# Relational GNN layer with residual layer norm in raw Bass: load waits, SP turn semaphore, and placement of DVE register loads

A Trainium2 kernel in raw Bass, reviewed for correctness before it was run.

## The reference

~~~python
import numpy as np
import jax
import jax.numpy as jnp
def _softmax(x, axis=-1):
    return jax.nn.softmax(x, axis=axis)
def _gelu(x):
    return jax.nn.gelu(x, approximate=True)
def _silu(x):
    return jax.nn.silu(x)
def _sigmoid(x):
    return jax.nn.sigmoid(x)
def _layernorm(x, axis=-1, eps=1e-05):
    m = jnp.mean(x, axis=axis, keepdims=True)
    v = jnp.var(x, axis=axis, keepdims=True)
    return (x - m) / jnp.sqrt(v + eps)
def _scatter_add(tgt, idx, src, axis=0):
    return tgt.at[idx].add(src)
def _segment_sum(src, seg, n):
    return jax.ops.segment_sum(src, seg, n)
kernel_name = 'mk_gnn_resnorm_d1_gnn_r8_0c96a6'
def setup_inputs(seed: int=0):
    np.random.seed(seed)
    _w = jnp.asarray
    def _rec_inputs():
        import jax
        import jax.numpy as jnp
        _gk = jax.random.key(seed)
        x = -0.0006008 + 1.001 * jax.random.normal(jax.random.fold_in(_gk, 1), (6250, 128), jnp.float32)
        src = jax.random.randint(jax.random.fold_in(_gk, 2), (200000,), 0, 6250, jnp.int32)
        dst = jax.random.randint(jax.random.fold_in(_gk, 3), (200000,), 0, 6250, jnp.int32)
        _o = jnp.argsort(dst, stable=True)
        src = src[_o]
        dst = dst[_o]
        edge_type_65 = jax.random.randint(jax.random.fold_in(_gk, 12), (200000,), 0, 65, jnp.int32)
        return (x, src, dst, edge_type_65)
    x, src, dst, edge_type_65 = _rec_inputs()
    def _L0_gnn_setup():
        import jax, jax.numpy as jnp
        import numpy as np
        EPS = 1e-05
        key = jax.random.key(seed)
        ks = jax.random.split(key, 10)
        N, E, F_IN, F_OUT, R = (2500, 80000, 128, 128, 65)
        x = jax.random.normal(ks[0], (N, F_IN), dtype=jnp.float32)
        edge_index = jax.random.randint(ks[1], (2, E), 0, N, dtype=jnp.int64)
        edge_type = jax.random.randint(ks[2], (E,), 0, R, dtype=jnp.int64)
        s = 1.0 / np.sqrt(F_IN)
        W_rel = jax.random.normal(ks[3], (R, F_IN, F_OUT), dtype=jnp.float32) * s
        W_root = jax.random.normal(ks[4], (F_IN, F_OUT), dtype=jnp.float32) * s
        bias = jax.random.normal(ks[5], (F_OUT,), dtype=jnp.float32) * s
        W_res = jax.random.normal(ks[6], (F_IN, F_OUT), dtype=jnp.float32) * s
        b_res = jax.random.normal(ks[7], (F_OUT,), dtype=jnp.float32) * s
        gamma = jnp.ones((F_OUT,), dtype=jnp.float32)
        beta = jnp.zeros((F_OUT,), dtype=jnp.float32)
        return {'x': x, 'edge_index': edge_index, 'edge_type': edge_type, 'W_rel': W_rel, 'W_root': W_root, 'bias': bias, 'W_res': W_res, 'b_res': b_res, 'gamma': gamma, 'beta': beta}
    _L0_gnn_all = _L0_gnn_setup()
    _L0_gnn_in = {k: v for k, v in _L0_gnn_all.items() if k in ('W_rel', 'W_root', 'bias', 'W_res', 'b_res', 'gamma', 'beta')}
    del _L0_gnn_all
    return {'x': x, 'src': src, 'dst': dst, 'edge_type_65': edge_type_65, 'L0_gnn_W_rel': _L0_gnn_in['W_rel'], 'L0_gnn_W_root': _L0_gnn_in['W_root'], 'L0_gnn_bias': _L0_gnn_in['bias'], 'L0_gnn_W_res': _L0_gnn_in['W_res'], 'L0_gnn_b_res': _L0_gnn_in['b_res'], 'L0_gnn_gamma': _L0_gnn_in['gamma'], 'L0_gnn_beta': _L0_gnn_in['beta']}
def reference(x, src, dst, edge_type_65, L0_gnn_W_rel, L0_gnn_W_root, L0_gnn_bias, L0_gnn_W_res, L0_gnn_b_res, L0_gnn_gamma, L0_gnn_beta):
    import jax
    import jax.numpy as jnp
    def _L0_gnn_ref(x, edge_index, edge_type, W_rel, W_root, bias, W_res, b_res, gamma, beta):
        import jax, jax.numpy as jnp
        import numpy as np
        EPS = 1e-05
        N, F_in = x.shape
        R = W_rel.shape[0]
        src, dst = (edge_index[0], edge_index[1])
        seg = dst * R + edge_type
        msrc = x[src]
        sums = jax.ops.segment_sum(msrc, seg, num_segments=N * R).reshape(N, R, F_in)
        cnt = jax.ops.segment_sum(jnp.ones_like(seg, dtype=x.dtype), seg, num_segments=N * R).reshape(N, R, 1)
        agg = sums / jnp.maximum(cnt, 1.0)
        conv = jnp.einsum('nri,rio->no', agg, W_rel) + x @ W_root + bias
        h = conv + x @ W_res + b_res
        mean = h.mean(axis=0)
        var = jnp.mean(jnp.square(h - mean), axis=0)
        h = (h - mean) * jax.lax.rsqrt(var + EPS) * gamma + beta
        return jax.nn.relu(h)
    edge_index = jnp.stack([src, dst])
    x = _layernorm(x + _L0_gnn_ref(x, edge_index, edge_type_65, L0_gnn_W_rel, L0_gnn_W_root, L0_gnn_bias, L0_gnn_W_res, L0_gnn_b_res, L0_gnn_gamma, L0_gnn_beta), axis=-1)
    return x
_drawn_inputs = setup_inputs
def setup_inputs(seed=0):
    import zlib
    import numpy as np
    out = dict(_drawn_inputs(seed))
    spreads = {'L0_gnn_gamma': (1.0, 0.2), 'L0_gnn_beta': (0.0, 0.1)}
    factors = {}
    for name, (base, spread) in spreads.items():
        noise = np.random.default_rng([zlib.crc32(name.encode()), seed]).standard_normal(out[name].shape)
        drawn = base * np.exp(spread * noise) if base else spread * noise
        out[name] = jnp.asarray(drawn.astype(out[name].dtype))
    for name, factor in factors.items():
        out[name] = (out[name] * factor).astype(out[name].dtype)
    return out
~~~

## The kernel before

This version failed with a semaphore race:

~~~text
SemaphoreRace: The program ends on core 0 but no engine of the core is ordered after these semaphore increments. Wait for each on core 0 before the program ends (a plain Pool drain also waits for Pool's own DMAs):
  semaphore $100 loaded_src: SP (I-60) (incremented it to 32)
~~~

~~~python
from contextlib import ExitStack
import concourse.bass as bass
from concourse import mybir
import numpy as np
F32 = mybir.dt.float32
BF16 = mybir.dt.bfloat16
I32 = mybir.dt.int32
ALU = mybir.AluOpType
ACT = mybir.ActivationFunctionType
AX = mybir.AxisListType
P = 128
CH = 16
WIN = 80
GE = P * CH
RPM = 4
EPS = 1e-5
def ceil_div(a, b):
    return -(-a // b)
def gnn(nc, x, src, dst, et, w_rel, w_root, bias, w_res, b_res, gamma, beta, out):
    N, F = x.shape
    E = src.shape[0]
    R = w_rel.shape[0]
    assert F == P and w_rel.shape[1] == P and w_rel.shape[2] == P
    NT = ceil_div(N, P)
    NLAST = N - (NT - 1) * P
    G = ceil_div(E, GE)
    ELAST = E - (G - 1) * GE
    PLAST = ELAST // CH
    assert ELAST % CH == 0 and G % 2 == 0 and NT % 2 == 1 and G == 2 * NT
    PASSES = ceil_div(N, WIN)
    NPIECE = R // RPM
    assert R == NPIECE * RPM + 1 and NPIECE % 4 == 0
    HC = N + WIN
    assert HC >= NT * P
    BG = 7
    NB = NT // BG
    assert NB * BG == NT and NB >= 2
    BNC = 250
    assert N % BNC == 0
    ytab = nc.dram_tensor("ytab", (NT * P * R, F), F32, kind="Internal").ap()
    etpad = nc.dram_tensor("etpad", (G * GE,), BF16, kind="Internal").ap()
    ytab_tiles = ytab.rearrange("(t p r) f -> t p (r f)", p=P, r=R)
    etpad_rows = etpad.rearrange("(g e) -> g e", e=GE)
    with ExitStack() as ctx:
        def sb(name, shape, dt):
            return ctx.enter_context(nc.sbuf_tensor(name, shape, dt))
        def pb(name, shape, dt):
            return ctx.enter_context(nc.psum_tensor(name, shape, dt))
        def sem(name):
            return ctx.enter_context(nc.semaphore(name))
        wall = sb("wall", [P, R * F], F32)
        stage = sb("stage", [P, 2, R * F], F32)
        H = sb("H", [P, HC], F32)
        CT = sb("CT", [R, HC], F32)
        srcs = sb("srcs", [P, G * CH], I32)
        dsts = sb("dsts", [P, G * CH], I32)
        ets = sb("ets", [P, G * CH], I32)
        et16 = sb("et16", [P, G * CH], BF16)
        drow = sb("drow", [1, G], F32)
        basec = sb("basec", [P, G], F32)
        passb = sb("passb", [P, PASSES], F32)
        dloc2 = sb("dloc2", [P, 2, CH], F32)
        onehot_n = sb("onehot_n", [P, CH, WIN], BF16)
        onehot_r = sb("onehot_r", [P, CH, R], BF16)
        idx = [sb(f"idx{s}", [P, CH], I32) for s in range(2)]
        etb = sb("etb", [R, 2, GE], BF16)
        rel1h = sb("rel1h", [R, 2, GE], BF16)
        wts = sb("wts", [P, 2, CH, WIN], F32)
        cf = sb("cf", [R, 4, WIN], F32)
        cinv = sb("cinv", [R, 2, 3, WIN], BF16)
        xt_in = sb("xt_in", [P, 2, F], F32)
        xT = [sb(f"xT{s}", [P, P], F32) for s in range(2)]
        wroot = sb("wroot", [P, F], F32)
        wres = sb("wres", [P, F], F32)
        ident = sb("ident", [P, P], F32)
        ones = sb("ones", [P, P], F32)
        iota_n = sb("iota_n", [P, WIN], F32)
        iota_r = sb("iota_r", [P, R], F32)
        pidx = sb("pidx", [P, 1], F32)
        cols = sb("cols", [P, 16], F32)
        flag = sb("flag", [1, 1], I32)
        bst = sb("bst", [P, N // BNC, 6], F32)
        ys = [stage[:, s, 0:CH * F].rearrange("p (k f) -> p k f", f=F) for s in range(2)]
        xin = [stage[:, s, 2 * BG * F:3 * BG * F].rearrange("p (t f) -> p t f", f=F) for s in range(2)]
        zo = [stage[:, s, 3 * BG * F:4 * BG * F].rearrange("p (t f) -> p t f", f=F) for s in range(2)]
        oo = [stage[:, s, 4 * BG * F:5 * BG * F].rearrange("p (t f) -> p t f", f=F) for s in range(2)]
        lst = [stage[:, s, 6 * BG * F:6 * BG * F + BG * 6].rearrange("p (t c) -> p t c", c=6) for s in range(2)]
        lmv = [stage[:, s, 6 * BG * F + 64:6 * BG * F + 64 + BG * 2].rearrange("p (t c) -> p t c", c=2)
               for s in range(2)]
        lrs = [stage[:, s, 6 * BG * F + 96:6 * BG * F + 96 + 3 * BG].rearrange("p (c t) -> p c t", c=3)
               for s in range(2)]
        B_BIAS, B_RES, GAM, BET, BSUM, MX, MN, BAD, MV, STD, SCL, SHF = 0, 1, 2, 3, 4, 5, 6, 7, 8, 10, 11, 12
        bank = [pb(f"bank{i}", [P, 512], F32) for i in range(4)]
        root_ps = pb("root_ps", [P, 512], F32)
        tr_ps = pb("tr_ps", [P, 512], F32)
        acc_ps = [pb(f"acc_ps{i}", [P, 512], F32) for i in range(2)]
        loaded = {n: sem("loaded_" + n) for n in ("src", "dst", "et", "wrel", "small")}
        padded = sem("padded")
        pads_in = sem("pads_in")
        consts = sem("consts")
        et16_done = sem("et16_done")
        etpad_in_dram = sem("etpad_in_dram")
        base_row = sem("base_row")
        base_ps = sem("base_ps")
        bad_rdy = sem("bad_rdy")
        bad_ps = sem("bad_ps")
        flag_rdy = sem("flag_rdy")
        dve_step = sem("dve_step")
        x_in = [sem(f"x_in{s}") for s in range(2)]
        xT_ps = sem("xT_ps")
        xT_rdy = sem("xT_rdy")
        piece_ps = sem("piece_ps")
        piece_out = sem("piece_out")
        root_done = sem("root_done")
        root_out = sem("root_out")
        tab_out = [sem(f"tab_out{s}") for s in range(2)]
        oh_rdy = sem("oh_rdy")
        cnt_ps = sem("cnt_ps")
        cnt_add = sem("cnt_add")
        cnt_step = sem("cnt_step")
        etb_in = [sem(f"etb_in{s}") for s in range(2)]
        idx_rdy = sem("idx_rdy")
        prep_step = sem("prep_step")
        rel_rdy = sem("rel_rdy")
        look_ps = sem("look_ps")
        wts_rdy = sem("wts_rdy")
        pool_turn = sem("pool_turn")
        gathered = [sem(f"gathered{s}") for s in range(2)]
        msg_ps = sem("msg_ps")
        msg_add = sem("msg_add")
        norm_rdy = sem("norm_rdy")
        std_rdy = sem("std_rdy")
        relu_rdy = sem("relu_rdy")
        tr_done = sem("tr_done")
        z_add = sem("z_add")
        fin_step = sem("fin_step")
        lv_rdy = sem("lv_rdy")
        lstd_rdy = sem("lstd_rdy")
        o_rdy = sem("o_rdy")
        xr_in = [sem(f"xr_in{s}") for s in range(2)]
        o_out = [sem(f"o_out{s}") for s in range(2)]
        block = ctx.enter_context(nc.Block())
        NC_SMALL = 7
        def col(c, n=1):
            return cols[:, c:c + n]
        def colvec(v):
            return v.rearrange("(p a) -> p a", a=1)
        def grp(t, g):
            return t[:, bass.ds(g * CH, CH)]
        def both_paths(eng, fast, general):
            eng.wait_ge(flag_rdy, 1)
            bad = eng.value_load(flag[0:1, 0:1], min_val=0, max_val=P)
            with eng.If(bad == 0):
                fast()
            with eng.Else():
                general()
        def general_passes(eng, one_pass, before_pass):
            with eng.Fori(0, PASSES) as p:
                one_pass(p)
                before_pass(p)
        @block.sync
        def _(sp):
            for n, t, v in (("dst", dsts, dst), ("et", ets, et), ("src", srcs, src)):
                full = v[0:(G - 1) * GE].rearrange("(g p k) -> p g k", p=P, k=CH)
                sp.dma_start(t[:, 0:(G - 1) * CH].rearrange("p (g k) -> p g k", k=CH), full).then_inc(loaded[n], 16)
                sp.wait_ge(padded, 2)
                sp.dma_start(t[0:PLAST, (G - 1) * CH:G * CH],
                             v[(G - 1) * GE:E].rearrange("(p k) -> p k", k=CH)).then_inc(loaded[n], 16)
            def load_x(i, s):
                sp.dma_start(xt_in[:, s, :], x[bass.ds(i * P, P), :]).then_inc(x_in[s], 16)
            load_x(0, 0)
            sp.dma_start(wroot[:], w_root).then_inc(loaded["small"], 16)
            sp.dma_start(wres[:], w_res).then_inc(loaded["small"], 16)
            for c, v in ((B_BIAS, bias), (B_RES, b_res), (GAM, gamma), (BET, beta)):
                sp.dma_start(col(c), colvec(v)).then_inc(loaded["small"], 16)
            sp.dma_start(wall[:].rearrange("p (r f) -> p r f", f=F),
                         w_rel.rearrange("r p f -> p r f")).then_inc(loaded["wrel"], 16)
            sp.wait_ge(et16_done, 1)
            sp.dma_start(etpad.rearrange("(g p k) -> p g k", p=P, k=CH),
                         et16[:].rearrange("p (g k) -> p g k", k=CH)).then_inc(etpad_in_dram, 16)
            load_x(1, 1)
            def store_tile(i, s):
                sp.wait_ge(piece_out, (i + 1) * NPIECE)
                sp.wait_ge(root_out, i + 1)
                sp.dma_start(ytab_tiles[bass.ds(i, 1), :, :].rearrange("t p c -> (t p) c"), stage[:, s, :]).then_inc(tab_out[s], 16)
            with sp.Fori(0, (NT - 3) // 2) as j:
                for s in range(2):
                    i = 2 * j + s
                    sp.wait_ge(xT_ps, i + 1)
                    load_x(i + 2, s)
                    store_tile(i, s)
            for i in range(NT - 3, NT):
                if i + 2 < NT - 1:
                    sp.wait_ge(xT_ps, i + 1)
                    load_x(i + 2, i % 2)
                elif i + 2 == NT - 1:
                    sp.wait_ge(xT_ps, i + 1)
                    sp.wait_ge(padded, 3)
                    sp.dma_start(xt_in[0:NLAST, i % 2, :], x[i * P + 2 * P:N, :]).then_inc(x_in[i % 2], 16)
                store_tile(i, i % 2)
            sp.wait_ge(etpad_in_dram, 16)
            def load_etb(p, g, s, first):
                if not first:
                    sp.wait_ge(rel_rdy, p * G + g - 1)
                sp.dma_start(etb[:, s, :], etpad_rows[bass.ds(g, 1), :].partition_broadcast(R) if False else
                             etpad_rows[bass.ds(g, 1), :].to_broadcast([R, GE])).then_inc(etb_in[s], 16)
            def etb_pass(p):
                for s in range(2):
                    load_etb(p, s, s, True)
                with sp.Fori(1, G // 2) as j:
                    for s in range(2):
                        load_etb(p, 2 * j + s, s, False)
            def general_after(p):
                sp.wait_ge(msg_add, (p + 1) * G)
            both_paths(sp, lambda: etb_pass(0), lambda: general_passes(sp, etb_pass, general_after))
            def rows(t, b, n):
                return t[bass.ds(b * BG * P, n * P), :].rearrange("(t p) f -> p t f", p=P)
            def load_res(b, s):
                if isinstance(b, int) and b == NB - 1:
                    sp.dma_start(xin[s][:, 0:BG - 1, :], rows(x, b, BG - 1)).then_inc(xr_in[s], 16)
                    sp.dma_start(xin[s][0:NLAST, BG - 1, :], x[(NT - 1) * P:N, :]).then_inc(xr_in[s], 16)
                else:
                    sp.dma_start(xin[s], rows(x, b, BG)).then_inc(xr_in[s], 16)
            sp.wait_ge(norm_rdy, 1)
            load_res(0, 0)
            load_res(1, 1)
            for b in range(NB):
                s = b % 2
                sp.wait_ge(o_rdy, b + 1)
                if b < NB - 1:
                    sp.dma_start(rows(out, b, BG), oo[s]).then_inc(o_out[s], 16)
                    if b + 2 < NB:
                        load_res(b + 2, s)
                else:
                    sp.dma_start(rows(out, b, BG - 1), oo[s][:, 0:BG - 1, :]).then_inc(o_out[s], 16)
                    sp.dma_start(out[(NT - 1) * P:N, :], oo[s][0:NLAST, BG - 1, :]).then_inc(o_out[s], 16)
            sp.wait_ge(o_out[(NB - 1) % 2], 16 * ((NB + 1) // 2 + 1))
            sp.wait_ge(o_out[NB % 2], 16 * (NB // 2))
        @block.gpsimd
        def _(pool):
            nc.gpsimd.memset(ets[:, (G - 1) * CH:G * CH], -1).then_inc(padded, 1)
            nc.gpsimd.memset(srcs[:, (G - 1) * CH:G * CH], 1).then_inc(padded, 1)
            pool.dma_start(dsts[PLAST:P, (G - 1) * CH:G * CH],
                           dst[E - CH:E].rearrange("(a k) -> a k", a=1).to_broadcast([P - PLAST, CH])).then_inc(pads_in, 16)
            nc.gpsimd.memset(ones[:], 1.0).then_inc(consts, 1)
            pool.wait_ge(consts, 1)
            nc.gpsimd.affine_select(out=ident[:], in_=ones[:], compare_op=ALU.is_equal, fill=0.0, base=0,
                                    pattern=[[-1, P]], channel_multiplier=1).then_inc(consts, 1)
            nc.gpsimd.iota(iota_n[:], [[1, WIN]], base=0, channel_multiplier=0,
                           allow_small_or_imprecise_dtypes=True).then_inc(consts, 1)
            nc.gpsimd.iota(iota_r[:], [[1, R]], base=0, channel_multiplier=0,
                           allow_small_or_imprecise_dtypes=True).then_inc(consts, 1)
            nc.gpsimd.iota(pidx[:], [[1, 1]], base=0, channel_multiplier=1,
                           allow_small_or_imprecise_dtypes=True).then_inc(consts, 1)
            nc.gpsimd.iota(passb[:], [[WIN, PASSES]], base=0, channel_multiplier=0,
                           allow_small_or_imprecise_dtypes=True).then_inc(consts, 1)
            nc.gpsimd.memset(CT[:], 0.0).then_inc(consts, 1)
            nc.gpsimd.memset(H[:, NT * P:HC], 0.0).then_inc(consts, 1)
            pool.wait_ge(xT_ps, NT - 2)
            nc.gpsimd.memset(xt_in[:, (NT - 1) % 2, :], 0.0).then_inc(padded, 1)
            for s in range(2):
                pool.wait_ge(tab_out[s], 16 * ((NT + 1 - s) // 2))
            def gather(p, g, s, first):
                pool.wait_ge(idx_rdy, p * G + g + 1)
                if not first:
                    pool.wait_ge(msg_ps, p * G + g - 1)
                pool.sem_inc(pool_turn)
                for k in range(CH):
                    pool.indirect_dma_start(
                        out=ys[s][:, k, :], out_offset=None, in_=ytab,
                        in_offset=bass.IndirectOffsetOnAxis(ap=idx[s][:, k:k + 1], axis=0)).then_inc(gathered[s], 16)
            def gather_pass(p):
                for s in range(2):
                    gather(p, s, s, True)
                with pool.Fori(1, G // 2) as j:
                    for s in range(2):
                        gather(p, 2 * j + s, s, False)
            def general_after(p):
                pool.wait_ge(msg_add, (p + 1) * G)
                pool.sem_inc(pool_turn)
            both_paths(pool, lambda: gather_pass(0), lambda: general_passes(pool, gather_pass, general_after))
        @block.tensor
        def _(pe):
            pe.wait_ge(base_row, 1)
            pe.wait_ge(consts, 2)
            nc.tensor.matmul(tr_ps[:, 256:256 + G], ones[0:1, :], drow[:], start=True, stop=True).then_inc(base_ps, 1)
            pe.wait_ge(bad_rdy, 1)
            nc.tensor.matmul(tr_ps[0:1, 384:385], col(BAD), ones[:, 0:1], start=True, stop=True).then_inc(bad_ps, 1)
            pe.wait_ge(flag_rdy, 1)
            def transpose_x(i, s, first, last):
                pe.wait_ge(x_in[s], 8 * (i - s) + 16)
                if not first:
                    pe.wait_ge(xT_rdy, i)
                nc.tensor.transpose(tr_ps[:, 0:P], xt_in[:, s, :], ident[:]).then_inc(xT_ps, 1)
            def table_tile(i, s, first, last):
                if not last:
                    transpose_x(i + 1, 1 - s, False, False)
                pe.wait_ge(xT_rdy, i + 1)
                for q in range(NPIECE):
                    if not (first and q < 4):
                        pe.wait_ge(piece_out, i * NPIECE + q - 3)
                    nc.tensor.matmul(bank[q % 4][:], xT[s][:], wall[:, q * 512:(q + 1) * 512],
                                     start=True, stop=True).then_inc(piece_ps, 1)
                    if q == 7:
                        if not first:
                            pe.wait_ge(root_out, i)
                        nc.tensor.matmul(root_ps[:, P:2 * P], xT[s][:], wall[:, NPIECE * 512:],
                                         start=True, stop=True)
                        nc.tensor.matmul(root_ps[:, 0:P], wroot[:], xT[s][:], start=True, stop=False)
                        nc.tensor.matmul(root_ps[:, 0:P], wres[:], xT[s][:], start=False,
                                         stop=True).then_inc(root_done, 1)
            def count_group(p, g, first):
                pe.wait_ge(oh_rdy, p * G + g + 1)
                if not first:
                    pe.wait_ge(cnt_add, p * G + g)
                for k in range(CH):
                    ins = nc.tensor.matmul(acc_ps[0][0:R, 0:WIN], onehot_r[:, k, :], onehot_n[:, k, :],
                                           start=(k == 0), stop=(k == CH - 1))
                ins.then_inc(cnt_ps, 1)
            pe.wait_ge(loaded["small"], 16 * (NC_SMALL - 1))
            pe.wait_ge(loaded["wrel"], 16)
            transpose_x(0, 0, True, False)
            def table_and_counts():
                table_tile(0, 0, True, False)
                count_group(0, 0, True)
                count_group(0, 1, False)
                with pe.Fori(0, (NT - 3) // 2) as j:
                    for u in (1, 2):
                        i = 2 * j + u
                        table_tile(i, u % 2, False, False)
                        count_group(0, 2 * i, False)
                        count_group(0, 2 * i + 1, False)
                for i in (NT - 2, NT - 1):
                    table_tile(i, i % 2, False, i == NT - 1)
                    count_group(0, 2 * i, False)
                    count_group(0, 2 * i + 1, False)
            def count_pass(p):
                count_group(p, 0, True)
                with pe.Fori(1, G) as g:
                    count_group(p, g, False)
            def count_after(p):
                pe.wait_ge(cnt_add, (p + 1) * G)
            def table_then_counts():
                table_tile(0, 0, True, False)
                with pe.Fori(0, (NT - 3) // 2) as j:
                    for u in (1, 2):
                        table_tile(2 * j + u, u % 2, False, False)
                for i in (NT - 2, NT - 1):
                    table_tile(i, i % 2, False, i == NT - 1)
                general_passes(pe, count_pass, count_after)
            def lookup(p, g, s, first):
                pe.wait_ge(rel_rdy, p * G + g + 1)
                rel = rel1h[:, s, :].rearrange("r (p k) -> r k p", k=CH)
                for b in range(4):
                    if not first:
                        pe.wait_ge(wts_rdy, (p * G + g - 1) * CH + 4 * b + 4)
                    for k in range(4 * b, 4 * b + 4):
                        for part in range(3):
                            ins = nc.tensor.matmul(bank[b][:, (k - 4 * b) * WIN:(k - 4 * b + 1) * WIN],
                                                   rel[:, k, :], cinv[:, s, part, :],
                                                   start=(part == 0), stop=(part == 2))
                    ins.then_inc(look_ps, 1)
            def messages(p, g, s, first2):
                pe.wait_ge(gathered[s], (p * (G // 2) + (g - s) // 2 + 1) * 16 * CH if not isinstance(g, int)
                           else p * (G // 2) * 16 * CH + (g // 2 + 1) * 16 * CH)
                if not first2:
                    pe.wait_ge(msg_add, p * G + g - 1)
                for k in range(CH):
                    pe.wait_ge(wts_rdy, (p * G + g) * CH + k + 1)
                    ins = nc.tensor.matmul(acc_ps[s][:, 0:WIN], ys[s][:, k, :], wts[:, s, k, :],
                                           start=(k == 0), stop=(k == CH - 1))
                ins.then_inc(msg_ps, 1)
            def message_pass(p):
                for g in range(2):
                    lookup(p, g, g, g == 0)
                    messages(p, g, g, True)
                with pe.Fori(1, G // 2) as j:
                    for s in range(2):
                        lookup(p, 2 * j + s, s, False)
                        messages(p, 2 * j + s, s, False)
            def general_after(p):
                pe.wait_ge(msg_add, (p + 1) * G)
            def fast():
                table_and_counts()
                pe.wait_ge(piece_out, NT * NPIECE)
                message_pass(0)
            def general():
                table_then_counts()
                pe.wait_ge(piece_out, NT * NPIECE)
                general_passes(pe, message_pass, general_after)
            both_paths(pe, fast, general)
            for b in range(NB):
                pe.wait_ge(relu_rdy, b + 1)
                for t in range(BG):
                    i = b * BG + t
                    if i >= 4:
                        pe.wait_ge(z_add, i - 3)
                    nc.tensor.transpose(bank[i % 4][:, 0:P], H[:, i * P:(i + 1) * P],
                                        ident[:]).then_inc(tr_done, 1)
        @block.scalar
        def _(act):
            def tile(i, s, first2):
                act.wait_ge(xT_ps, i + 1)
                nc.scalar.activation(xT[s][:], tr_ps[:, 0:P], ACT.Copy).then_inc(xT_rdy, 1)
                if not first2:
                    act.wait_ge(tab_out[s], 8 * (i - s))
                for q in range(NPIECE):
                    act.wait_ge(piece_ps, i * NPIECE + q + 1)
                    nc.scalar.activation(stage[:, s, q * 512:(q + 1) * 512], bank[q % 4][:],
                                         ACT.Copy).then_inc(piece_out, 1)
                act.wait_ge(root_done, i + 1)
                nc.scalar.activation(H[:, bass.ds(i * P, P)], root_ps[:, 0:P], ACT.Identity, bias=col(BSUM))
                nc.scalar.activation(stage[:, s, NPIECE * 512:], root_ps[:, P:2 * P],
                                     ACT.Copy).then_inc(root_out, 1)
            act.wait_ge(base_ps, 1)
            act.wait_ge(dve_step, 2)
            tile(0, 0, True)
            tile(1, 1, True)
            with act.Fori(1, NT // 2) as j:
                for s in range(2):
                    tile(2 * j + s, s, False)
            tile(NT - 1, 0, False)
            act.wait_ge(norm_rdy, 1)
            nc.scalar.activation(col(STD), col(STD), ACT.Sqrt).then_inc(std_rdy, 1)
            act.wait_ge(norm_rdy, 2)
            for b in range(NB):
                h = H[:, b * BG * P:(b + 1) * BG * P]
                nc.scalar.activation(h, h, ACT.Relu, bias=col(SHF), scale=col(SCL)).then_inc(relu_rdy, 1)
                if b >= 1:
                    act.wait_ge(lv_rdy, b)
                    nc.scalar.activation(lrs[(b - 1) % 2][:, 1, :], lrs[(b - 1) % 2][:, 0, :],
                                         ACT.Sqrt).then_inc(lstd_rdy, 1)
            act.wait_ge(lv_rdy, NB)
            nc.scalar.activation(lrs[(NB - 1) % 2][:, 1, :], lrs[(NB - 1) % 2][:, 0, :],
                                 ACT.Sqrt).then_inc(lstd_rdy, 1)
        @block.vector
        def _(dve):
            dve.wait_ge(loaded["small"], 16 * (NC_SMALL - 1))
            nc.vector.tensor_tensor(col(BSUM), col(B_BIAS), col(B_RES), ALU.add).then_inc(dve_step, 1)
            dve.wait_ge(loaded["dst"], 32)
            dve.wait_ge(pads_in, 16)
            nc.vector.tensor_copy(drow[:], dsts[0:1, :].rearrange("p (g k) -> p g k", k=CH)[:, :, 0]
                                  ).then_inc(base_row, 1)
            dve.wait_ge(base_ps, 1)
            nc.vector.tensor_copy(basec[:], tr_ps[:, 256:256 + G]).then_inc(dve_step, 1)
            dve.wait_ge(dve_step, 2)
            local = stage[:, 0, 0:G * CH].rearrange("p (g k) -> p g k", k=CH)
            nc.vector.tensor_tensor(local, dsts[:].rearrange("p (g k) -> p g k", k=CH),
                                    basec[:].rearrange("p (g a) -> p g a", a=1).to_broadcast([P, G, CH]),
                                    ALU.subtract).then_inc(dve_step, 1)
            dve.wait_ge(dve_step, 3)
            nc.vector.tensor_reduce(col(MX), stage[:, 0, 0:G * CH], AX.X, ALU.max).then_inc(dve_step, 1)
            nc.vector.tensor_reduce(col(MN), stage[:, 0, 0:G * CH], AX.X, ALU.min).then_inc(dve_step, 1)
            dve.wait_ge(dve_step, 5)
            nc.vector.tensor_scalar(col(MX), col(MX), float(WIN - 1), None, ALU.is_gt).then_inc(dve_step, 1)
            dve.wait_ge(dve_step, 6)
            nc.vector.scalar_tensor_tensor(out=col(BAD), in0=col(MN), scalar=0.0, in1=col(MX), op0=ALU.is_lt,
                                           op1=ALU.max).then_inc(bad_rdy, 1)
            dve.wait_ge(bad_ps, 1)
            nc.vector.tensor_copy(flag[:], tr_ps[0:1, 384:385]).then_inc(flag_rdy, 1)
            dve.wait_ge(loaded["et"], 32)
            nc.vector.tensor_copy(et16[:], ets[:]).then_inc(et16_done, 1)
            dve.wait_ge(consts, 8)
            def bcast_k(t2, n):
                return t2.rearrange("p (k a) -> p k a", a=1).to_broadcast([t2.shape[0], CH, n])
            def bcast_n(t2, n):
                return t2.rearrange("p (a n) -> p a n", a=1).to_broadcast([t2.shape[0], CH, n])
            def local_dst(g, slot, base_col):
                return nc.vector.tensor_tensor(dloc2[:, slot, :], grp(dsts, g), base_col.to_broadcast([P, CH]),
                                               ALU.subtract)
            def count_build(p, g, base_col, first):
                if not first:
                    dve.wait_ge(cnt_ps, p * G + g)
                local_dst(g, 0, base_col).then_inc(cnt_step, 1)
                nc.vector.tensor_tensor(onehot_r[:], bcast_n(iota_r[:], R), bcast_k(grp(ets, g), R),
                                        ALU.is_equal).then_inc(cnt_step, 1)
                dve.wait_ge(cnt_step, (p * G + g) * 2 + 2)
                nc.vector.tensor_tensor(onehot_n[:], bcast_n(iota_n[:], WIN), bcast_k(dloc2[:, 0, :], WIN),
                                        ALU.is_equal).then_inc(oh_rdy, 1)
            def count_sum(p, g, base):
                dve.wait_ge(cnt_ps, p * G + g + 1)
                w = CT[:, bass.ds(base, WIN)]
                nc.vector.tensor_tensor(w, w, acc_ps[0][0:R, 0:WIN], ALU.add).then_inc(cnt_add, 1)
            def fast_base(g):
                return dve.value_load(dsts[0:1, bass.ds(g * CH, 1)], min_val=0, max_val=N - 1)
            def fast_col(g):
                return basec[:, bass.ds(g, 1)]
            def count_one(p, g, base_of, col_of, first):
                count_build(p, g, col_of(g), first)
                count_sum(p, g, base_of(g))
            def count_pass(p, base_of, col_of):
                count_one(p, 0, base_of, col_of, True)
                with dve.Fori(1, G) as g:
                    dve.wait_ge(cnt_add, p * G + g)
                    count_one(p, g, base_of, col_of, False)
            NPREP = 7
            def prepare(p, g, s, first2, base_of, col_of):
                n = (p * G + g) * NPREP
                if not first2:
                    dve.wait_ge(msg_ps, p * G + g - 1)
                nc.vector.scalar_tensor_tensor(out=idx[s][:], in0=grp(srcs, g), scalar=float(R), in1=grp(ets, g),
                                               op0=ALU.mult, op1=ALU.add).then_inc(idx_rdy, 1)
                local_dst(g, s, col_of(g)).then_inc(prep_step, 1)
                nc.vector.tensor_scalar(cf[:, 0, :], CT[:, bass.ds(base_of(g), WIN)], 1.0, None,
                                        ALU.max).then_inc(prep_step, 1)
                dve.wait_ge(prep_step, n + 2)
                nc.vector.reciprocal(cf[:, 1, :], cf[:, 0, :]).then_inc(prep_step, 1)
                dve.wait_ge(prep_step, n + 3)
                nc.vector.tensor_copy(cinv[:, s, 0, :], cf[:, 1, :]).then_inc(prep_step, 1)
                dve.wait_ge(prep_step, n + 4)
                nc.vector.tensor_tensor(cf[:, 2, :], cf[:, 1, :], cinv[:, s, 0, :], ALU.subtract
                                        ).then_inc(prep_step, 1)
                dve.wait_ge(prep_step, n + 5)
                nc.vector.tensor_copy(cinv[:, s, 1, :], cf[:, 2, :]).then_inc(prep_step, 1)
                dve.wait_ge(prep_step, n + 6)
                nc.vector.tensor_tensor(cinv[:, s, 2, :], cf[:, 2, :], cinv[:, s, 1, :], ALU.subtract
                                        ).then_inc(prep_step, 1)
                if isinstance(g, int):
                    dve.wait_ge(etb_in[s], p * (G // 2) * 16 + (g // 2 + 1) * 16)
                else:
                    dve.wait_ge(etb_in[s], (p * (G // 2) + (g - s) // 2 + 1) * 16)
                dve.wait_ge(prep_step, n + 7)
                nc.vector.tensor_scalar(rel1h[:, s, :], etb[:, s, :], pidx[0:R, :], None,
                                        ALU.is_equal).then_inc(rel_rdy, 1)
            def weigh(p, g, s):
                for k in range(CH):
                    if k % 4 == 0:
                        dve.wait_ge(look_ps, (p * G + g) * 4 + k // 4 + 1)
                    nc.vector.scalar_tensor_tensor(
                        out=wts[:, s, k, :], in0=iota_n[:], scalar=dloc2[:, s, k:k + 1],
                        in1=bank[k // 4][:, (k % 4) * WIN:(k % 4 + 1) * WIN],
                        op0=ALU.is_equal, op1=ALU.mult).then_inc(wts_rdy, 1)
            def add_messages(p, g, s, base_of):
                dve.wait_ge(msg_ps, p * G + g + 1)
                w = H[:, bass.ds(base_of(g), WIN)]
                nc.vector.tensor_tensor(w, w, acc_ps[s][:, 0:WIN], ALU.add).then_inc(msg_add, 1)
            def message_pass(p, base_of, col_of):
                prepare(p, 0, 0, True, base_of, col_of)
                prepare(p, 1, 1, True, base_of, col_of)
                weigh(p, 0, 0)
                add_messages(p, 0, 0, base_of)
                with dve.Fori(0, (G - 2) // 2) as j:
                    for u in (1, 2):
                        g = 2 * j + u
                        prepare(p, g + 1, (u + 1) % 2, False, base_of, col_of)
                        weigh(p, g, u % 2)
                        dve.wait_ge(msg_add, p * G + g)
                        add_messages(p, g, u % 2, base_of)
                weigh(p, G - 1, 1)
                dve.wait_ge(msg_add, p * G + G - 1)
                add_messages(p, G - 1, 1, base_of)
            def fast():
                count_pass(0, fast_base, fast_col)
                dve.wait_ge(cnt_add, G)
                dve.wait_ge(root_out, NT)
                message_pass(0, fast_base, fast_col)
            def general():
                def bases(p):
                    return lambda g: p * WIN, lambda g: passb[:, bass.ds(p, 1)]
                general_passes(dve, lambda p: count_pass(p, *bases(p)), lambda p: dve.wait_ge(cnt_add, (p + 1) * G))
                dve.wait_ge(root_out, NT)
                general_passes(dve, lambda p: message_pass(p, *bases(p)), lambda p: dve.wait_ge(msg_add, (p + 1) * G))
            both_paths(dve, fast, general)
            dve.wait_ge(msg_add, G)
            k0 = 6
            for c in range(N // BNC):
                nc.vector.bn_stats(bst[:, c, :], H[:, c * BNC:(c + 1) * BNC]).then_inc(dve_step, 1)
            k0 += N // BNC
            dve.wait_ge(dve_step, k0)
            nc.vector.bn_aggr(col(MV, 2), bst[:].rearrange("p c s -> p (c s)")).then_inc(dve_step, 1)
            dve.wait_ge(dve_step, k0 + 1)
            nc.vector.tensor_scalar(col(STD), col(MV + 1), EPS, None, ALU.add).then_inc(norm_rdy, 1)
            dve.wait_ge(std_rdy, 1)
            nc.vector.reciprocal(col(SCL), col(STD)).then_inc(dve_step, 1)
            dve.wait_ge(dve_step, k0 + 2)
            nc.vector.tensor_tensor(col(SCL), col(SCL), col(GAM), ALU.mult).then_inc(dve_step, 1)
            dve.wait_ge(dve_step, k0 + 3)
            nc.vector.tensor_tensor(col(SHF), col(MV), col(SCL), ALU.mult).then_inc(dve_step, 1)
            dve.wait_ge(dve_step, k0 + 4)
            nc.vector.tensor_tensor(col(SHF), col(BET), col(SHF), ALU.subtract).then_inc(norm_rdy, 1)
            def begin(b):
                s = b % 2
                dve.wait_ge(xr_in[s], 16 * (b // 2 + 1) + (16 if b == NB - 1 else 0))
                for t in range(BG):
                    i = b * BG + t
                    n = NLAST if i == NT - 1 else P
                    dve.wait_ge(tr_done, i + 1)
                    nc.vector.tensor_tensor(zo[s][0:n, t, :], xin[s][0:n, t, :], bank[i % 4][0:n, 0:P],
                                            ALU.add).then_inc(z_add, 1)
                for t in range(BG):
                    i = b * BG + t
                    n = NLAST if i == NT - 1 else P
                    dve.wait_ge(z_add, i + 1)
                    nc.vector.bn_stats(lst[s][0:n, t, :], zo[s][0:n, t, :]).then_inc(fin_step, 1)
                for t in range(BG):
                    n = NLAST if b * BG + t == NT - 1 else P
                    dve.wait_ge(fin_step, step[0] + t + 1)
                    nc.vector.bn_aggr(lmv[s][0:n, t, :], lst[s][0:n, t, :]).then_inc(fin_step, 1)
                step[0] += 2 * BG
                dve.wait_ge(fin_step, step[0])
                nc.vector.tensor_scalar(lrs[s][:, 0, :], lmv[s][:, :, 1], EPS, None, ALU.add).then_inc(lv_rdy, 1)
            def end(b):
                s = b % 2
                dve.wait_ge(lstd_rdy, b + 1)
                nc.vector.reciprocal(lrs[s][:, 2, :], lrs[s][:, 1, :]).then_inc(fin_step, 1)
                step[0] += 1
                dve.wait_ge(fin_step, step[0])
                if b >= 2:
                    dve.wait_ge(o_out[s], 16 * (b // 2))
                for t in range(BG):
                    n = NLAST if b * BG + t == NT - 1 else P
                    ins = nc.vector.tensor_scalar(oo[s][0:n, t, :], zo[s][0:n, t, :], lmv[s][0:n, t, 0:1],
                                                  lrs[s][0:n, 2, t:t + 1], ALU.subtract, ALU.mult)
                ins.then_inc(o_rdy, 1)
            step = [0]
            nc.vector.memset(lmv[(NB - 1) % 2], 1.0).then_inc(fin_step, 1)
            step[0] += 1
            dve.wait_ge(fin_step, 1)
            begin(0)
            for b in range(1, NB):
                begin(b)
                end(b - 1)
            end(NB - 1)
_INS = ['x', 'src', 'dst', 'edge_type_65', 'L0_gnn_W_rel', 'L0_gnn_W_root', 'L0_gnn_bias', 'L0_gnn_W_res',
        'L0_gnn_b_res', 'L0_gnn_gamma', 'L0_gnn_beta']
def kernel(**inputs):
    import numpy as _np
    import concourse.bacc as _bacc
    from concourse import mybir as _mybir
    from concourse.bass_utils import run_bass_kernel_spmd as _run
    nc = _bacc.Bacc("TRN2", target_bir_lowering=False, num_devices=1)
    arrays, args = {}, []
    for name in _INS:
        a = _np.ascontiguousarray(inputs[name])
        arrays[f"in_{name}_dram"] = a
        args.append(nc.dram_tensor(f"in_{name}_dram", a.shape, _mybir.dt.from_np(a.dtype), kind="ExternalInput").ap())
    args.append(nc.dram_tensor("out_0_dram", inputs["x"].shape, _mybir.dt.float32, kind="ExternalOutput").ap())
    gnn(nc, *args)
    r = _run(nc, [arrays], core_ids=[0])
    return r.results[0]["out_0_dram"]
~~~

## The change

The edit makes an engine wait for the source-index load, whose completion nothing consumed, by adding a wait on `loaded["src"]` in the DVE prelude. It gives SP a turn semaphore, as Pool already has, incremented between computed waits and the DMAs that follow them. It also reads each group's base node into a register ahead of the waits in `count_one`, `prepare` and `add_messages`. The arithmetic and the schedule of groups, tiles and passes stay the same.

~~~diff
--- before.py
+++ after.py
@@ -124,8 +124,9 @@
         rel_rdy = sem("rel_rdy")
         look_ps = sem("look_ps")
         wts_rdy = sem("wts_rdy")
         pool_turn = sem("pool_turn")
+        sp_turn = sem("sp_turn")
         gathered = [sem(f"gathered{s}") for s in range(2)]
         msg_ps = sem("msg_ps")
         msg_add = sem("msg_add")
         norm_rdy = sem("norm_rdy")
@@ -181,13 +182,15 @@
             load_x(1, 1)
             def store_tile(i, s):
                 sp.wait_ge(piece_out, (i + 1) * NPIECE)
                 sp.wait_ge(root_out, i + 1)
+                sp.sem_inc(sp_turn)
                 sp.dma_start(ytab_tiles[bass.ds(i, 1), :, :].rearrange("t p c -> (t p) c"), stage[:, s, :]).then_inc(tab_out[s], 16)
             with sp.Fori(0, (NT - 3) // 2) as j:
                 for s in range(2):
                     i = 2 * j + s
                     sp.wait_ge(xT_ps, i + 1)
+                    sp.sem_inc(sp_turn)
                     load_x(i + 2, s)
                     store_tile(i, s)
             for i in range(NT - 3, NT):
                 if i + 2 < NT - 1:
@@ -201,18 +204,19 @@
             sp.wait_ge(etpad_in_dram, 16)
             def load_etb(p, g, s, first):
                 if not first:
                     sp.wait_ge(rel_rdy, p * G + g - 1)
-                sp.dma_start(etb[:, s, :], etpad_rows[bass.ds(g, 1), :].partition_broadcast(R) if False else
-                             etpad_rows[bass.ds(g, 1), :].to_broadcast([R, GE])).then_inc(etb_in[s], 16)
+                    sp.sem_inc(sp_turn)
+                sp.dma_start(etb[:, s, :], etpad_rows[bass.ds(g, 1), :].to_broadcast([R, GE])).then_inc(etb_in[s], 16)
             def etb_pass(p):
                 for s in range(2):
                     load_etb(p, s, s, True)
                 with sp.Fori(1, G // 2) as j:
                     for s in range(2):
                         load_etb(p, 2 * j + s, s, False)
             def general_after(p):
                 sp.wait_ge(msg_add, (p + 1) * G)
+                sp.sem_inc(sp_turn)
             both_paths(sp, lambda: etb_pass(0), lambda: general_passes(sp, etb_pass, general_after))
             def rows(t, b, n):
                 return t[bass.ds(b * BG * P, n * P), :].rearrange("(t p) f -> p t f", p=P)
             def load_res(b, s):
@@ -458,8 +462,9 @@
                                            op1=ALU.max).then_inc(bad_rdy, 1)
             dve.wait_ge(bad_ps, 1)
             nc.vector.tensor_copy(flag[:], tr_ps[0:1, 384:385]).then_inc(flag_rdy, 1)
             dve.wait_ge(loaded["et"], 32)
+            dve.wait_ge(loaded["src"], 32)
             nc.vector.tensor_copy(et16[:], ets[:]).then_inc(et16_done, 1)
             dve.wait_ge(consts, 8)
             def bcast_k(t2, n):
                 return t2.rearrange("p (k a) -> p k a", a=1).to_broadcast([t2.shape[0], CH, n])
@@ -485,24 +490,27 @@
                 return dve.value_load(dsts[0:1, bass.ds(g * CH, 1)], min_val=0, max_val=N - 1)
             def fast_col(g):
                 return basec[:, bass.ds(g, 1)]
             def count_one(p, g, base_of, col_of, first):
+                base = base_of(g)
+                if not first:
+                    dve.wait_ge(cnt_add, p * G + g)
                 count_build(p, g, col_of(g), first)
-                count_sum(p, g, base_of(g))
+                count_sum(p, g, base)
             def count_pass(p, base_of, col_of):
                 count_one(p, 0, base_of, col_of, True)
                 with dve.Fori(1, G) as g:
-                    dve.wait_ge(cnt_add, p * G + g)
                     count_one(p, g, base_of, col_of, False)
             NPREP = 7
             def prepare(p, g, s, first2, base_of, col_of):
                 n = (p * G + g) * NPREP
+                base = base_of(g)
                 if not first2:
                     dve.wait_ge(msg_ps, p * G + g - 1)
                 nc.vector.scalar_tensor_tensor(out=idx[s][:], in0=grp(srcs, g), scalar=float(R), in1=grp(ets, g),
                                                op0=ALU.mult, op1=ALU.add).then_inc(idx_rdy, 1)
                 local_dst(g, s, col_of(g)).then_inc(prep_step, 1)
-                nc.vector.tensor_scalar(cf[:, 0, :], CT[:, bass.ds(base_of(g), WIN)], 1.0, None,
+                nc.vector.tensor_scalar(cf[:, 0, :], CT[:, bass.ds(base, WIN)], 1.0, None,
                                         ALU.max).then_inc(prep_step, 1)
                 dve.wait_ge(prep_step, n + 2)
                 nc.vector.reciprocal(cf[:, 1, :], cf[:, 0, :]).then_inc(prep_step, 1)
                 dve.wait_ge(prep_step, n + 3)
@@ -529,27 +537,30 @@
                     nc.vector.scalar_tensor_tensor(
                         out=wts[:, s, k, :], in0=iota_n[:], scalar=dloc2[:, s, k:k + 1],
                         in1=bank[k // 4][:, (k % 4) * WIN:(k % 4 + 1) * WIN],
                         op0=ALU.is_equal, op1=ALU.mult).then_inc(wts_rdy, 1)
-            def add_messages(p, g, s, base_of):
+            def add_messages(p, g, s, base, first):
+                if not first:
+                    dve.wait_ge(msg_add, p * G + g)
                 dve.wait_ge(msg_ps, p * G + g + 1)
-                w = H[:, bass.ds(base_of(g), WIN)]
+                w = H[:, bass.ds(base, WIN)]
                 nc.vector.tensor_tensor(w, w, acc_ps[s][:, 0:WIN], ALU.add).then_inc(msg_add, 1)
             def message_pass(p, base_of, col_of):
                 prepare(p, 0, 0, True, base_of, col_of)
                 prepare(p, 1, 1, True, base_of, col_of)
+                base = base_of(0)
                 weigh(p, 0, 0)
-                add_messages(p, 0, 0, base_of)
+                add_messages(p, 0, 0, base, True)
                 with dve.Fori(0, (G - 2) // 2) as j:
                     for u in (1, 2):
                         g = 2 * j + u
                         prepare(p, g + 1, (u + 1) % 2, False, base_of, col_of)
+                        base = base_of(g)
                         weigh(p, g, u % 2)
-                        dve.wait_ge(msg_add, p * G + g)
-                        add_messages(p, g, u % 2, base_of)
+                        add_messages(p, g, u % 2, base, False)
+                base = base_of(G - 1)
                 weigh(p, G - 1, 1)
-                dve.wait_ge(msg_add, p * G + G - 1)
-                add_messages(p, G - 1, 1, base_of)
+                add_messages(p, G - 1, 1, base, False)
             def fast():
                 count_pass(0, fast_base, fast_col)
                 dve.wait_ge(cnt_add, G)
                 dve.wait_ge(root_out, NT)
~~~

## The check

The check is the build for the chip, then a run in the instruction-level simulator with its race detector on. The run must end, and the outputs must be finite and agree with the reference within bounds. The ways it can end:

A. it passes
B. a data race: two accesses to the same memory (SBUF, PSUM or DRAM) that nothing orders, a PSUM bank conflict among them
C. a semaphore race: a wait that different increments can meet, or an increment or clear that is not ordered with a wait and can change what the wait sees
D. deadlock or hang: instructions wait on each other for ever, whether the build finds the cycle, the simulator stops, or the run times out
E. NaN or inf turns up in an output or on the way
F. wrong values: finite, but they differ from the reference by more than the check allows
G. a read of memory that was never written or still holds another tile's data, or an access out of bounds
H. the build refuses the kernel: no space, an operand or instruction that the hardware rules do not allow, or a check of the builder such as low-precision accumulation
I. the chip stops the program with an error

## The review, before the run

Sizes: NT=49, G=98, NPIECE=16, NB=7, NLAST=106, PLAST=84. A group of 2048 sorted edges spans about 64 nodes, so WIN=80 holds, the flag is zero and the fast path runs.

**Reported fault.** `loaded["src"]` receives two DMAs of 16. The new `dve.wait_ge(loaded["src"], 32)` needs both. SP issues both before it waits for anything from DVE, so no cycle arises. The wait also orders `srcs` before `prepare`, which had no wait of its own on that load before. The padding memset reaches DVE through `padded` ≥ 2, the SP tail DMA and then `loaded`.

**Other final increments.**
- `etb_in` reaches 49·16 and is waited at that value.
- `gathered` reaches 49·256 and PE waits for it.
- `tab_out` ends at 400 and 384, both waited by Pool.
- `o_out` ends at 80 and 48, both waited by SP.
- `prep_step`, `cnt_step`, `fin_step` and `dve_step` (35) are each waited at their last value.

**`sp_turn`.** It has no waiter. `pool_turn` has none either and was absent from the earlier report, so an engine's own sequencer increment appears to count as ordered. It is incremented about 190 times on this path.

**Moved register loads.** `dsts` is never rewritten after the prelude wait, so an earlier `value_load` reads the same value. In the message loop, `prepare` takes its base for g+1 and `base = base_of(g)` is taken afterwards, so `add_messages` uses the right group. The bound is 6249+80=6329, within HC=6330.

**Same-engine read after write.**
- `CT`: `cnt_add` ≥ g is now waited inside `count_one`, before the next `count_sum`.
- `H`: `msg_add` ≥ g is waited at the head of `add_messages` for every group but the first. The first is covered by `root_out` ≥ 49.
- `dloc2`, `cf` and `cinv`: seven `prep_step` increments per group match NPREP and the n+2 to n+7 waits.

**Buffers used again.**
- `idx`, `wts`, `rel1h`, `cinv` and `dloc2` for group g wait for `msg_ps` ≥ g−1, which follows every reader of group g−2.
- `ys` has the same guard on Pool. `etb` is guarded by `rel_rdy` ≥ g−1.
- `stage` as table staging is guarded by `tab_out` ≥ 8(i−s).
- DVE's scratch use of `stage` ends before `flag_rdy`, which PE waits for before the first transpose.
- `xin` overlaps `ys` in columns 1792–2047, but it loads after `norm_rdy`, hence after all messages.

**PSUM.** The eight tensors fill eight banks.
- Table pieces wait for `piece_out` ≥ 16i+q−3, and lookups wait for the previous group's `wts_rdy`.
- `acc_ps[0]` passes from counts to messages through `cnt_add` = G, DVE's `prepare` and `rel_rdy`.
- Several `start=True` matmuls share a bank. The Trainium skill's PSUM page says this clears bits and not data, and every earlier group there is already complete.

**Progress.** `prepare(g+1)` needs messages through g−1, whose weights are already written. SP's load of g+1 needs `rel_rdy` ≥ g, also done. `begin(b+2)` needs a load issued after `end(b)`, which comes earlier in DVE order.

**Uninitialised data.** The last x tile is zeroed before 106 rows are loaded. `H` past column 6272 and `CT` are memset. Padding edges have relation −1, zero weight and the valid index 64. `lmv[0]` is preset to 1.0.

**Numerics.** Indices stay below 406,250 and so are exact in fp32. The reciprocal count is carried in three bf16 parts. Batch statistics use 25 equal chunks of 250.

**Space.** SBUF comes to about 212,640 bytes per partition against about 212,800, unchanged. The edit adds only one semaphore.

**Least trust.** ACT's `H` write carries no increment of its own and relies on in-order completion before `root_out`. That is the place to doubt, along with the unwaited `sp_turn`.

Chances: A 0.72, B 0.08, C 0.07, D 0.03, E 0.01, F 0.04, G 0.02, H 0.02, I 0.01.

Forecast: A.

## The result

The version passed the check.

## Why

**The reported fault.** The version before failed because nothing was ordered after `loaded_src`, which the tool says SP "incremented it to 32". The new line `dve.wait_ge(loaded["src"], 32)` supplies that wait, and this version passed.

SP sends two DMAs of 16 on that semaphore, so 32 means that both have landed. A wait for 16 would have left the last increment unconsumed (not run).

The same line orders the data. In the fast path `srcs` is read only in `prepare`, later on DVE.

The wait cannot form a cycle. SP issues all six index loads after waiting only for `padded` to reach 2, and Pool's first two memsets give that. SP first waits for DVE at `sp.wait_ge(et16_done, 1)`, after those loads.

**The new semaphore.** `sp_turn` has no waiter. On the fast path it is incremented 23·2·2 + 3 + 48·2 = 191 times. `pool_turn` is built the same way and was absent from the earlier report. The pass agrees that such increments are accepted.

**The moved register loads.** `dsts` is not rewritten after the prelude, so an earlier read gives the same base. In the message loop `prepare` reads a base for group g+1 in its own scope, and `base = base_of(g)` follows it. Passing g+1's base to `add_messages` would have added sums to the wrong window of `H` (not run).

**Sums into `CT` and `H`.** Neighbouring windows overlap, so each addition must see the one before.
- For counts, `dve.wait_ge(cnt_add, p * G + g)` now stands in `count_one`, ahead of the next `count_sum`.
- For messages, `dve.wait_ge(msg_add, p * G + g)` opens `add_messages` for every group but the first.
- The first addition into `H` follows `dve.wait_ge(root_out, NT)`.
- The lookups of `CT` follow `dve.wait_ge(cnt_add, G)`.

Passing `first` as true to `add_messages` for a later group would have dropped the `msg_add` wait between two overlapping additions and left their order to the other waits, such as the one for `msg_ps` (not run). For counts, PE's own wait for `cnt_add` before each group's matmuls also carries the order.

**Two-slot buffers.** Before group g, from the third group on, `prepare` and `gather` wait for `msg_ps` to reach g−1, which means that messages 0 to g−2 are done. That frees `idx`, `rel1h`, `cinv`, `wts`, `dloc2` and `ys` in the slot. `etb` is freed by `sp.wait_ge(rel_rdy, p * G + g - 1)`. For `etb`, a threshold one lower would allow overwriting while group g−2 is still being read (not run). For the others the order is given twice: `add_messages` for group g−2 waits for `msg_ps` to reach g−1 before DVE comes to `prepare` for g, and `gather` also waits for the `idx_rdy` that this `prepare` raises.

**Progress.** On DVE the order is `prepare` for g+1, `weigh` for g, then `add_messages` for g. The first needs messages only through g−1, whose weights are already written. The edit left this order as it was, and this version ran to its end.

**Shared staging.** Pool waits for `tab_out` at 400 and 384 before gathering. That orders the gathers after all 25 and 24 table stores, and frees `stage` for `ys`.

**What the evidence does not settle.** The edit bundles three things. The failing report explains only the `loaded["src"]` wait. No run has the `loaded["src"]` wait without `sp_turn` and the moved register loads, and the failing report gives no sign that either was needed. By the input sizes a group spans about 64 nodes against a window of 80, so the general path was very probably built but not executed.

## On a chip

The pass leaves open whether ScalarE's write to `H`, which carries no increment, has landed when the later activation raises `root_out`. The code relies on it. The Trainium skill's PSUM page calls the ScalarE queue strict FIFO and says an engine-attached update fires on its own instruction's completion, but the pages state in-order completion for matmuls and do not state it for ScalarE activations.

## The review in hindsight

The forecast was right. The deciding step was to match the one reported semaphore against its two increments of 16, see that "The new `dve.wait_ge(loaded["src"], 32)` needs both", and show that SP issues both before any wait on DVE.

A second useful step was comparing `sp_turn` with `pool_turn`. Because `pool_turn` was already unwaited and absent from the failing report, the new semaphore could be judged from evidence.

The review then recounted the final increments of several other semaphores and the two-slot guards, and those counts hold. It placed least trust in ACT's write to `H` and in `sp_turn`; neither was reported.

No real flaw stands out.

## What to carry to other kernels

When a tool reports an increment that nothing waits for, look for the data behind it as well: here the load that nobody waited for was also read later. Wait for the full total of every DMA on that semaphore, and check that the issuing engine reaches all of them before it waits on the new waiter. When a register load is moved across waits, check that its source has already been waited for at the new place, that it is not rewritten in between and that each use still gets its own group's value.
